# Moving the first layer norm's normalise step from the Vector engine to GpSimd in the attention phase

A Trainium2 kernel in raw Bass, reviewed for correctness before it was run.

## The reference

~~~python
import numpy as np
import jax
import jax.numpy as jnp
def _softmax(x, axis=-1):
    return jax.nn.softmax(x, axis=axis)
def _gelu(x):
    return jax.nn.gelu(x, approximate=True)
def _silu(x):
    return jax.nn.silu(x)
def _sigmoid(x):
    return jax.nn.sigmoid(x)
def _layernorm(x, axis=-1, eps=1e-05):
    m = jnp.mean(x, axis=axis, keepdims=True)
    v = jnp.var(x, axis=axis, keepdims=True)
    return (x - m) / jnp.sqrt(v + eps)
def _scatter_add(tgt, idx, src, axis=0):
    return tgt.at[idx].add(src)
def _segment_sum(src, seg, n):
    return jax.ops.segment_sum(src, seg, n)
kernel_name = 'mk_flamingo_gated_d1_seqx_r4_7540d6'
def setup_inputs(seed: int=0):
    np.random.seed(seed)
    _w = jnp.asarray
    def _rec_inputs():
        import jax
        import jax.numpy as jnp
        _rk = jax.random.key(seed)
        x = 7.22e-05 + 1 * jax.random.normal(jax.random.fold_in(_rk, 1), (64, 128, 512), jnp.float32)
        _lenS = 128 - jax.random.randint(jax.random.fold_in(_rk, 7), (64,), 0, max(1, 128 // 4) + 1, jnp.int32)
        _lenS2 = 128 - jax.random.randint(jax.random.fold_in(_rk, 8), (64,), 0, max(1, 128 // 4) + 1, jnp.int32)
        _ctx_512P = jax.random.normal(jax.random.fold_in(_rk, 11), (64, 16, 128), jnp.float32)
        _ctx_512c = jax.random.dirichlet(jax.random.fold_in(_rk, 511), 0.3 * jnp.ones((16,), jnp.float32), (64, 128))
        _ctx_512t = jnp.einsum('bsk,bkd->bsd', _ctx_512c, _ctx_512P)
        _ctx_512t = _ctx_512t * jax.lax.rsqrt(jnp.mean(jnp.square(_ctx_512t)) + 1e-12) * 0.953939
        ctx_512 = -0.000514642 + 1.00011 * (_ctx_512t + 0.3 * jax.random.normal(jax.random.fold_in(_rk, 611), (64, 128, 128), jnp.float32))
        _g = jax.random.normal(jax.random.fold_in(_rk, 9001), (2, 1), jnp.float32)
        _g = jnp.sign(_g) * jnp.maximum(jnp.abs(_g), 1.0) + (_g == 0) * 1.0
        g_xattn = _g[0]
        g_ffn = _g[1]
        return (x, ctx_512, g_xattn, g_ffn)
    x, ctx_512, g_xattn, g_ffn = _rec_inputs()
    def _L0_xattn_setup():
        import jax, jax.numpy as jnp
        import numpy as np
        import math
        NUM_Q_HEADS = 32
        NUM_KV_HEADS = 8
        key = jax.random.key(seed)
        k1, k2, k3 = jax.random.split(key, 3)
        B, S, E = (2, 512, 512)
        kv_E = NUM_KV_HEADS * (E // NUM_Q_HEADS)
        q = jax.random.normal(k1, (B, S, E), dtype=jnp.float32)
        k = jax.random.normal(k2, (B, S, kv_E), dtype=jnp.float32)
        v = jax.random.normal(k3, (B, S, kv_E), dtype=jnp.float32)
        return {'q': q, 'k': k, 'v': v}
    _L0_xattn_all = _L0_xattn_setup()
    _L0_xattn_in = {k: v for k, v in _L0_xattn_all.items() if k in ()}
    del _L0_xattn_all
    def _L0_ffn_setup():
        import jax, jax.numpy as jnp
        import numpy as np
        B, S, H = (1, 256, 512)
        E, K = (32, 4)
        F, FS = (352, 1408)
        CAP = 64
        def silu(x):
            return x * jax.nn.sigmoid(x)
        key = jax.random.key(seed)
        ks = jax.random.split(key, 9)
        sc = 0.02
        return {'hidden_states': jax.random.normal(ks[0], (B, S, H), jnp.float32), 'Wr': jax.random.normal(ks[1], (H, E), jnp.float32) * sc, 'Wg': jax.random.normal(ks[2], (E, H, F), jnp.float32) * sc, 'Wu': jax.random.normal(ks[3], (E, H, F), jnp.float32) * sc, 'Wd': jax.random.normal(ks[4], (E, F, H), jnp.float32) * sc, 'Wsg': jax.random.normal(ks[5], (H, FS), jnp.float32) * sc, 'Wsu': jax.random.normal(ks[6], (H, FS), jnp.float32) * sc, 'Wsd': jax.random.normal(ks[7], (FS, H), jnp.float32) * sc, 'Wse': jax.random.normal(ks[8], (H, 1), jnp.float32) * sc}
    _L0_ffn_all = _L0_ffn_setup()
    _L0_ffn_in = {k: v for k, v in _L0_ffn_all.items() if k in ('Wr', 'Wg', 'Wu', 'Wd', 'Wsg', 'Wsu', 'Wsd', 'Wse')}
    del _L0_ffn_all
    return {'x': x, 'ctx_512': ctx_512, 'g_xattn': g_xattn, 'g_ffn': g_ffn, 'L0_ffn_Wr': _L0_ffn_in['Wr'], 'L0_ffn_Wg': _L0_ffn_in['Wg'], 'L0_ffn_Wu': _L0_ffn_in['Wu'], 'L0_ffn_Wd': _L0_ffn_in['Wd'], 'L0_ffn_Wsg': _L0_ffn_in['Wsg'], 'L0_ffn_Wsu': _L0_ffn_in['Wsu'], 'L0_ffn_Wsd': _L0_ffn_in['Wsd'], 'L0_ffn_Wse': _L0_ffn_in['Wse']}
def reference(x, ctx_512, g_xattn, g_ffn, L0_ffn_Wr, L0_ffn_Wg, L0_ffn_Wu, L0_ffn_Wd, L0_ffn_Wsg, L0_ffn_Wsu, L0_ffn_Wsd, L0_ffn_Wse):
    import jax
    import jax.numpy as jnp
    def _L0_xattn_ref(q, k, v):
        import jax, jax.numpy as jnp
        import numpy as np
        import math
        NUM_Q_HEADS = 32
        NUM_KV_HEADS = 8
        B, S, E = q.shape
        H, KV = (NUM_Q_HEADS, NUM_KV_HEADS)
        D = E // H
        G = H // KV
        scale = math.sqrt(D)
        qh = q.reshape(B, S, KV, G, D).transpose(0, 2, 3, 1, 4)
        kh = k.reshape(B, S, KV, D).transpose(0, 2, 1, 3)
        vh = v.reshape(B, S, KV, D).transpose(0, 2, 1, 3)
        scores = jnp.einsum('bkgsd,bktd->bkgst', qh, kh) / scale
        weights = jax.nn.softmax(scores, axis=-1)
        out = jnp.einsum('bkgst,bktd->bkgsd', weights, vh)
        return out.transpose(0, 3, 1, 2, 4).reshape(B, S, E)
    def _L0_ffn_ref(hidden_states, Wr, Wg, Wu, Wd, Wsg, Wsu, Wsd, Wse):
        import jax, jax.numpy as jnp
        import numpy as np
        B, S, H = (1, 256, 512)
        E, K = (32, 4)
        F, FS = (352, 1408)
        CAP = 64
        def silu(x):
            return x * jax.nn.sigmoid(x)
        b, s_len, h = hidden_states.shape
        x = hidden_states.reshape(-1, h)
        T = x.shape[0]
        probs = jax.nn.softmax(x @ Wr, axis=-1)
        topw, topi = jax.lax.top_k(probs, K)
        topw = topw / jnp.sum(topw, axis=-1, keepdims=True)
        shared = silu(x @ Wsg) * (x @ Wsu) @ Wsd
        shared = shared * jax.nn.sigmoid(x @ Wse)
        sel = topi.reshape(-1)
        w = topw.reshape(-1)
        tok = jnp.repeat(jnp.arange(T), K)
        oh = jax.nn.one_hot(sel, E, dtype=jnp.int32)
        pos = (jnp.cumsum(oh, axis=0) * oh).sum(-1) - 1
        valid = (pos < CAP).astype(x.dtype)
        posc = jnp.clip(pos, 0, CAP - 1)
        xe = jnp.zeros((E, CAP, h), x.dtype).at[sel, posc].add(x[tok] * valid[:, None])
        g = silu(jnp.einsum('ech,ehf->ecf', xe, Wg))
        u = jnp.einsum('ech,ehf->ecf', xe, Wu)
        ye = jnp.einsum('ecf,efh->ech', g * u, Wd)
        y_pair = ye[sel, posc] * (w * valid)[:, None]
        out = shared.at[tok].add(y_pair)
        return out.reshape(b, s_len, h)
    x = x + jnp.tanh(g_xattn[0]) * _L0_xattn_ref(_layernorm(x, axis=-1), ctx_512, ctx_512)
    x = x + jnp.tanh(g_ffn[0]) * _L0_ffn_ref(_layernorm(x, axis=-1), L0_ffn_Wr, L0_ffn_Wg, L0_ffn_Wu, L0_ffn_Wd, L0_ffn_Wsg, L0_ffn_Wsu, L0_ffn_Wsd, L0_ffn_Wse)
    return x
_drawn_inputs = setup_inputs
def setup_inputs(seed=0):
    import zlib
    import numpy as np
    out = dict(_drawn_inputs(seed))
    spreads = {}
    factors = {'L0_ffn_Wr': 8.0,
     'L0_ffn_Wg': 8.0,
     'L0_ffn_Wu': 8.0,
     'L0_ffn_Wd': 8.0,
     'L0_ffn_Wse': 64.0,
     'L0_ffn_Wsg': 5.636,
     'L0_ffn_Wsu': 5.511,
     'L0_ffn_Wsd': 5.522}
    for name, (base, spread) in spreads.items():
        noise = np.random.default_rng([zlib.crc32(name.encode()), seed]).standard_normal(out[name].shape)
        drawn = base * np.exp(spread * noise) if base else spread * noise
        out[name] = jnp.asarray(drawn.astype(out[name].dtype))
    for name, factor in factors.items():
        out[name] = (out[name] * factor).astype(out[name].dtype)
    return out
~~~

## The kernel before

This version passed the check below.

Parts that the change does not touch are left out, as marked.

~~~python
import concourse.bass as bass
from concourse import mybir
from contextlib import ExitStack
F32 = mybir.dt.float32
F32R = mybir.dt.float32r
U32 = mybir.dt.uint32
I32 = mybir.dt.int32
ALU = mybir.AluOpType
ACT = mybir.ActivationFunctionType
AX = mybir.AxisListType
NB, S, E = 64, 128, 512
NH, NKV, D = 32, 8, 16
G = NH // NKV
KC = E // 128
TOK = NB * S
NE, TOPK, CAP = 32, 4, 64
FE, FS = 352, 1408
FC = FS // 128
EPS = 1e-5
NC = 4
ROW = E + 2 * TOPK
TILE = 512
NT = TOK // TILE
TB = TILE // S
NPAIR = NE // 2
FEC = [(0, 128), (128, 128), (256, FE - 256)]
WCH = FS // (NB // 2)
def wait(eng, sem, value):
    if not isinstance(value, int) or value > 0:
        eng.wait_ge(sem, value)
def alone(eng, sem):
    eng.sem_inc(sem, 1)
class Count:
# ... lines 34 to 61 left out
def build(nc, x, ctx_in, g_xattn, g_ffn, Wr, Wg, Wu, Wd, Wsg, Wsu, Wsd, Wse, out):
    x_t = x
    out_rows = out.rearrange("b s e -> (b s) e")
    xn_dram = nc.dram_tensor("xn_rows", (TOK + 1, ROW), F32, kind="Internal").ap()
    xT_dram = nc.dram_tensor("xn_cols", (KC, 128, TOK), F32, kind="Internal").ap()
    stack = ExitStack()
    with stack:
        def maker(scope):
            def sb(name, shape, dt=F32):
                return scope.enter_context(nc.sbuf_tensor(name, shape, dt))
            def ps(name, shape, dt=F32):
                return scope.enter_context(nc.psum_tensor(name, shape, dt))
            def sem(name):
                return scope.enter_context(nc.semaphore(name))
# ... lines 76 to 86 left out
        WORK = TOK // 4
# ... lines 88 to 92 left out
        with ExitStack() as scope:
            sb, ps, sem = maker(scope)
            xs = [sb(f"xs{i}", [128, E]) for i in range(2)]
            xres = [sb(f"xres{i}", [128, E]) for i in range(2)]
            kv = [sb(f"kv{i}", [128, NKV * D]) for i in range(2)]
            vals = [sb(f"vals{i}", [128, NKV, 32]) for i in range(2)]
            ks = sb("ks", [128, NKV, 64])
            qraw = [sb(f"qraw{i}", [128, E]) for i in range(2)]
            qs = [sb(f"qs{i}", [128, NC, G, 2, 64]) for i in range(2)]
            qt = [sb(f"qt{i}", [128, NC, G * 128], F32R) for i in range(2)]
# ... lines 103 to 113 left out
            st1, st2 = sb("st1", [128, 6]), sb("st2", [128, 6])
            mv1 = [sb(f"mv1_{i}", [128, 2]) for i in range(2)]
            mv2 = [sb(f"mv2_{i}", [128, 2]) for i in range(2)]
            ve1, rs1 = sb("ve1", [128, 1]), sb("rs1", [128, 1])
            ve2, rs2 = sb("ve2", [128, 1]), sb("rs2", [128, 1])
            mhalf = sb("mhalf", [128, 1])
# ... lines 120 to 145 left out
            wr_in, g_in = sem("wr_in"), sem("g_in")
            spare_d, spare_p, spare_s = sem("spare_d"), sem("spare_p"), sem("spare_s")
            consts, tanh_done = sem("consts"), sem("tanh_done")
            pads, id0 = sem("pads"), sem("id0")
            wst_in, whi_done, wlo_done, x_first_in = sem("wst_in"), sem("whi_done"), sem("wlo_done"), sem("x_first_in")
            rs1_done, rs2_done, qraw_done = sem("rs1_done"), sem("rs2_done"), sem("qraw_done")
            top_done, kept = sem("top_done"), sem("kept")
            stat1, stat2 = sem("stat1"), sem("stat2")
            ks_done, qs_done, xn_done = sem("ks_done"), sem("qs_done"), sem("xn_done")
            pool_chain, dve_chain = sem("pool_chain"), sem("dve_chain")
            tq_mm, k_mm, p1_mm, p2_mm = sem("tq_mm"), sem("k_mm"), sem("p1_mm"), sem("p2_mm")
# ... lines 157 to 161 left out
            FIRST, LAST = 5, 61
# ... lines 163 to 185 left out
            def _(sp):
# ... lines 187 to 191 left out
                def load_in(b):
                    wait(sp, qraw_done, b.n - 1)
                    sp.dma_start(xs[b.par][:, :], x_t[b.n]).then_inc(x_in[b.par], 16)
                    wait(sp, ks_done, b.n - 1)
                    sp.dma_start(kv[b.par][:, :], ctx_in[b.n]).then_inc(kv_in[b.par], 16)
                def body(B):
# ... lines 198 to 201 left out
                    for c in range(NC):
# ... lines 203 to 217 left out
                        if c == 1:
# ... lines 219 to 221 left out
                                wait(sp, pv_mm, 2 * (B.n - 1))
                                if isinstance(B.n, int) and B.n < 2:
                                    sp.wait_ge(pads, 4)
                                sp.dma_start(vals[B.par][:, :, 0:D], ctx_in[B.n].rearrange("t (g d) -> t g d", d=D)).then_inc(v_in[B.par], 16)
                            if (B - 3).ok:
                                b = B - 3
                                wait(sp, xnT_done, b.n + 1)
                                alone(sp, spare_s)
                                sp.dma_start(xT_dram[:, :, bass.ts(b.n, 128)].rearrange("k p t -> p k t"), xnT[b.par][:, :, :]).then_inc(xnT_out[b.par], 16)
                        if c == 2 and (B - 2).ok:
                            b = B - 2
                            wait(sp, x2_done, b.n + 1)
                            sp.dma_start(out_rows[bass.ts(b.n, 128), :], x2[b.par][:, :]).then_inc(x2_out[b.par], 16)
                    if weights_load(B):
                        wait(sp, wlo_done, B.pair)
                        alone(sp, spare_s)
                        for w, src in enumerate((Wsg, Wsu)):
                            sp.dma_start(wst[:, w, :, :], src.rearrange("(k p) n -> p k n", p=128)[:, :, bass.ts(B.pair, WCH)]).then_inc(wst_in, 16)
                    if isinstance(B.n, int) and B.n == LAST:
                        for i in range(2):
                            sp.wait_ge(xnT_out[i], 32)
                        sp.dma_start(x_first[:, :, :], xT_dram[:, :, 0:TILE].rearrange("k p t -> p k t")).then_inc(x_first_in, 16)
                iterations(sp, body)
                sp.wait_ge(x_first_in, 16)
                for s in (x2_out, xn_out, xnT_out):
                    for i in range(2):
                        sp.wait_ge(s[i], 16 * (NB // 2))
            @block.gpsimd
            def _(pool):
                nc.gpsimd.memset(ident[:, :], 0.0).then_inc(id0, 1)
                pool.wait_ge(id0, 1)
                nc.gpsimd.affine_select(out=ident[:, :], in_=ident[:, :], compare_op=ALU.not_equal, fill=1.0, base=0,
                                        pattern=[[-1, 128]], channel_multiplier=1).then_inc(consts, 1)
                nc.gpsimd.memset(mhalf[:, :], -0.5).then_inc(id0, 1)
                pool.wait_ge(id0, 2)
                nc.gpsimd.iota(iota_e[:, :], pattern=[[1, NE]], base=0, channel_multiplier=0,
                               allow_small_or_imprecise_dtypes=True).then_inc(id0, 1)
                pool.wait_ge(id0, 3)
                nc.gpsimd.iota(key_of[:, :], pattern=[[-S, NB]], base=TOK, channel_multiplier=-1,
                               allow_small_or_imprecise_dtypes=True).then_inc(id0, 1)
                pool.wait_ge(id0, 4)
                pool.wait_ge(pads, 8)
                chain = Count(pool_chain)
                def inverse_root(b, stat, mv, ve, rs, used, done):
                    pool.wait_ge(stat, b.n + 1)
                    alone(pool, spare_p)
                    chain.inc(nc.gpsimd.tensor_scalar(ve[:, :], mv[b.par][:, 1:2], EPS, None, ALU.add))
                    chain.wait(pool)
                    wait(pool, used, b.n)
                    alone(pool, spare_p)
                    nc.gpsimd.tensor_tensor(rs[:, :], ve[:, :], mhalf[:, :], ALU.pow).then_inc(done, 1)
                def k_stacks(b):
                    pool.wait_ge(kv_in[b.par], 16 * (b.half + 1))
                    wait(pool, k_mm, b.n)
                    alone(pool, spare_p)
                    kin = kv[b.par][:, :].rearrange("p (g d) -> p g d", d=D)
                    nc.gpsimd.tensor_scalar(ks[:, :, 16:32].bitcast(F32R), kin, 1.0, 0.0, ALU.mult, ALU.add)
                    chain.inc(nc.gpsimd.tensor_scalar(ks[:, :, 48:64].bitcast(F32R), kin, 1.0, 0.0, ALU.mult, ALU.add))
                    chain.wait(pool)
                    nc.gpsimd.tensor_tensor(ks[:, :, 32:48], kin, ks[:, :, 16:32], ALU.subtract).then_inc(ks_done, 1)
                def q_stacks(b):
                    pool.wait_ge(qraw_done, b.n + 1)
                    wait(pool, tq_mm, 4 * (b.n - 1))
                    alone(pool, spare_p)
                    def stack(part, g2):
                        return qs[b.par][:, :, :, g2, 16 * part:16 * part + 16]
                    def heads(g2):
                        return qraw[b.par][:, :].rearrange("p (c g i d) -> p c g i d", g=2, i=G, d=D)[:, :, g2, :, :]
                    for part in (1, 2):
                        for g2 in range(2):
                            last = nc.gpsimd.tensor_scalar(stack(part, g2).bitcast(F32R), heads(g2), 1.0, 0.0, ALU.mult, ALU.add)
                    chain.inc(last)
                    chain.wait(pool)
                    for g2 in range(2):
                        last = nc.gpsimd.tensor_tensor(stack(3, g2), heads(g2), stack(1, g2), ALU.subtract)
                    last.then_inc(qs_done, 1)
                def body(B):
                    if isinstance(B.n, int) and B.n == 0:
                        inverse_root(B, stat1, mv1, ve1, rs1, qraw_done, rs1_done)
                        k_stacks(B)
                        q_stacks(B)
                        inverse_root(B + 1, stat1, mv1, ve1, rs1, qraw_done, rs1_done)
                    if (B + 1).ok:
                        k_stacks(B + 1)
                        q_stacks(B + 1)
                    if (B + 2).ok:
                        inverse_root(B + 2, stat1, mv1, ve1, rs1, qraw_done, rs1_done)
                    if (B - 2).ok:
                        inverse_root(B - 2, stat2, mv2, ve2, rs2, xn_done, rs2_done)
                    if weights_split(B):
                        pool.wait_ge(whi_done, B.pair + 1)
                        alone(pool, spare_p)
                        nc.gpsimd.tensor_tensor(w_cols(wgu_l, B.pair), wst_cols, w_cols(wgu_h, B.pair).bitcast(F32), ALU.subtract).then_inc(wlo_done, 1)
                    b = B - 4
                    if b.ok:
                        pool.wait_ge(top_done, b.n + 1)
                        alone(pool, spare_p)
                        nc.gpsimd.tensor_copy(top_val[:, bass.ts(b.n, TOPK)], v8[:, 0:TOPK])
                        nc.gpsimd.tensor_copy(gate_z[:, bass.ts(b.n, 1)], lg[:, NE:NE + 1])
                        nc.gpsimd.tensor_copy(top_idx[:, bass.ts(b.n, TOPK)], idx_f[:, :])
                        nc.gpsimd.tensor_tensor(two_sum[:, :, :], is_top[:, 0:2, :], is_top[:, 2:4, :], ALU.add).then_inc(kept, 1)
                        pool.wait_ge(kept, b.n + 1)
                        alone(pool, spare_p)
                        chain.inc(nc.gpsimd.tensor_tensor(one_sum[:, :], two_sum[:, 0, :], two_sum[:, 1, :], ALU.add))
                        chain.wait(pool)
                        alone(pool, spare_p)
                        nc.gpsimd.tensor_tensor(chosen[:, bass.ts(b.n, 1), :].rearrange("p a e -> p (a e)"), one_sum[:, :],
                                                key_of[:, bass.ts(b.n, 1)].to_broadcast([128, NE]), ALU.mult)
                chain.per_turn = 2 * (1 + 1 + 1 + 1 + 1)
                iterations(pool, body, chain)
            @block.scalar
            def _(act):
                act.wait_ge(g_in, 32)
                nc.scalar.activation(tanh_x[:, :], gx[:, :], ACT.Tanh).then_inc(tanh_done, 1)
                nc.scalar.activation(tanh_f[:, :], gf[:, :], ACT.Tanh).then_inc(tanh_done, 1)
                act.wait_ge(pads, 8)
                def k_evac(b):
                    act.wait_ge(k_mm, b.n + 1)
                    wait(act, p2_mm, 4 * (b.n - 1))
                    nc.scalar.activation(kt[b.par][0:64, :, 0:128], p_pv[0:64, :].rearrange("p (c t) -> p c t", c=NC), ACT.Copy)
                    nc.scalar.activation(kt[b.par][64:128, :, 128:256], p_pv[64:128, :].rearrange("p (c t) -> p c t", c=NC),
                                         ACT.Copy).then_inc(kt_done, 1)
                def q_evac(b, c):
                    act.wait_ge(tq_mm, 4 * b.n + c + 1)
                    wait(act, p2_mm, 4 * (b.n - 2) + c + 1)
                    nc.scalar.activation(qt[b.par][:, c, :], p_tq[:, :], ACT.Copy).then_inc(tq_done, 1)
                def pv_evac(b, s):
                    act.wait_ge(pv_mm, 2 * b.n + s + 1)
                    wait(act, ot_mm, 2 * (b.n - 1) + s + 1)
                    nc.scalar.activation(ot_sb[s][:, :], p_pv[:, :], ACT.Copy).then_inc(pv_done, 1)
                def body(B):
                    if isinstance(B.n, int) and B.n == 0:
                        k_evac(B)
                        q_evac(B, 0)
                    for c in range(NC):
                        b = B - 1
                        if b.ok:
                            act.wait_ge(p2_mm, 4 * b.n + c + 1)
                            wait(act, pv_mm, 2 * (b.n - 1) + c // 2 + 1)
# ... lines 361 to 368 left out
                        if c == 0 and (B - 2).ok:
                            pv_evac(B - 2, 1)
                        if c == 2 and (B - 1).ok:
                            pv_evac(B - 1, 0)
                        if c == 3 and (B + 1).ok:
                            k_evac(B + 1)
                        if c < 3 and B.ok:
                            q_evac(B, c + 1)
                        if c == 3 and (B + 1).ok:
                            q_evac(B + 1, 0)
                        b, cc = (B - 1, 3) if c == 0 else (B, c - 1)
                        if b.ok:
                            act.wait_ge(mt_mm, 4 * b.n + cc + 1)
                            wait(act, mrow_in[cc % 2], 32 * (2 * b.n + cc // 2))
                            nc.scalar.activation(mt[cc % 2][:, :], p_mt[:, :], ACT.Copy).then_inc(mt_done, 1)
                    if weights_split(B):
                        act.wait_ge(wst_in, 32 * (B.pair + 1))
                        nc.scalar.activation(w_cols(wgu_h, B.pair), wst_cols, ACT.Copy).then_inc(whi_done, 1)
                iterations(act, body)
            @block.vector
            def _(dve):
                for i in range(2):
                    nc.vector.memset(vals[i][:, :, 16:32], 0.0).then_inc(pads, 1)
                dve.wait_ge(pads, 2)
                for i in range(2):
                    nc.vector.memset(vals[i][:, :, 16:17], 1.0).then_inc(pads, 1)
                for i in range(2):
                    nc.vector.memset(qs[i][:, :, :, :, 0:16], 0.0).then_inc(pads, 1)
                nc.vector.memset(kt[0][:, :, :].bitcast(F32), 0.0)
                nc.vector.memset(kt[1][:, :, :].bitcast(F32), 0.0).then_inc(pads, 1)
                nc.vector.memset(ks[:, :, 0:16], 0.0).then_inc(dve_chain, 1)
                chain = Count(dve_chain)
                chain.at = 1
                chain.wait(dve)
                nc.vector.memset(ks[:, :, 0:1], 1.0).then_inc(pads, 1)
                dve.wait_ge(id0, 3)
                dve.wait_ge(tanh_done, 2)
                def stats(source, st):
                    chain.inc(nc.vector.bn_stats(st[:, :], source))
                    return chain.value()
                def aggregate(b, st, count, mv, done):
                    dve.wait_ge(dve_chain, count)
                    alone(dve, spare_d)
                    nc.vector.bn_aggr(mv[b.par][:, :], st[:, :]).then_inc(done, 1)
                def stats_x(b):
                    dve.wait_ge(x_in[b.par], 16 * (b.half + 1))
                    return stats(xs[b.par][:, :], st1)
                def layer_norm(b, source, mv, rs, ready, target, done):
                    dve.wait_ge(ready, b.n + 1)
                    nc.vector.tensor_scalar(target[b.par][:, :], source[b.par][:, :], mv[b.par][:, 0:1], rs[:, 0:1],
                                            ALU.subtract, ALU.mult).then_inc(done, 1)
                def norm_x(b):
                    wait(dve, qs_done, b.n - 1)
                    layer_norm(b, xs, mv1, rs1, rs1_done, qraw, qraw_done)
                def p_out():
                    return p_ot[:, :].rearrange("p (i q r) -> p i q r", i=G, q=4)
                def invert_sums(b, s):
                    dve.wait_ge(ot_mm, 2 * b.n + s + 1)
                    chain.inc(nc.vector.reciprocal(rec[:, :].rearrange("p (i q) -> p i q", i=G), p_out()[:, :, :, D]))
                    return chain.value()
                def normalise(b, s, count):
                    dve.wait_ge(dve_chain, count)
                    if s == 0:
                        wait(dve, x2_done, b.n)
                    ov = o_sb[:, 256 * s:256 * s + 256].rearrange("p (q i d) -> p i q d", q=4, i=G)
                    rv = rec[:, :].rearrange("p (i q) -> p i q", i=G).unsqueeze(3).to_broadcast([128, G, 4, D])
                    nc.vector.tensor_tensor(ov, p_out()[:, :, :, 0:D], rv, ALU.mult).then_inc(ot_done, 1)
                def body(B):
                    if isinstance(B.n, int) and B.n == 0:
                        aggregate(B, st1, stats_x(B), mv1, stat1)
                        norm_x(B)
                        aggregate(B + 1, st1, stats_x(B + 1), mv1, stat1)
                    for c in range(NC):
                        if c == 2 and (B - 2).ok:
                            b = B - 2
                            dve.wait_ge(ot_done, 2 * b.n + 2)
                            dve.wait_ge(xres_in[b.par], 16 * (b.half + 1))
                            wait(dve, x2_out[b.par], 16 * b.half)
                            nc.vector.scalar_tensor_tensor(x2[b.par][:, :], o_sb[:, :], tanh_x[:, 0:1], xres[b.par][:, :],
                                                           ALU.mult, ALU.add).then_inc(x2_done, 1)
                        if c == 2 and (B - 4).ok:
                            b = B - 4
                            dve.wait_ge(lg_mm, b.n + 1)
                            wait(dve, kept, b.n)
                            nc.vector.tensor_copy(lg[:, :], p_ot[:, 0:NE + 1]).then_inc(lg_done, 1)
                        if c == 1:
                            if (B - 2).ok:
                                inverted = invert_sums(B - 2, 1)
                            if (B + 2).ok:
                                aggregate(B + 2, st1, x_stats, mv1, stat1)
                            if (B - 2).ok:
                                normalise(B - 2, 1, inverted)
                        if c == 2 and (B - 2).ok:
                            dve.wait_ge(x2_done, (B - 2).n + 1)
                            x2_stats = stats(x2[B.par][:, :], st2)
                        if B.ok:
                            dve.wait_ge(p1_mm, 4 * B.n + c + 1)
                            wait(dve, mt_mm, 4 * B.n + c - 1)
                            nc.vector.tensor_reduce(negmax[c % 2][:, :].rearrange("p (g i) -> p i g", i=G),
                                                    p_max[:, :, :].rearrange("p a (h g t) -> p (a h) g t", g=2, t=128),
                                                    AX.X, ALU.max, negate=True).then_inc(max_done, 1)
                        if c == 0:
                            if (B + 1).ok:
                                norm_x(B + 1)
                            if (B + 2).ok:
                                x_stats = stats_x(B + 2)
                        if c == 2 and (B - 4).ok:
                            dve.wait_ge(lg_done, (B - 4).n + 1)
                            alone(dve, spare_d)
                            chain.inc(nc.vector.max(v8[:, :], lg[:, 0:NE]))
                            top_count = chain.value()
                        if c == 2 and (B - 2).ok:
                            aggregate(B - 2, st2, x2_stats, mv2, stat2)
                        if c == 2 and (B - 4).ok:
                            dve.wait_ge(dve_chain, top_count)
                            alone(dve, spare_d)
                            chain.inc(nc.vector.max_index(i8[:, :], v8[:, :], lg[:, 0:NE]))
                            top_count = chain.value()
                        if c == 3 and (B - 4).ok:
                            dve.wait_ge(dve_chain, top_count)
                            alone(dve, spare_d)
                            chain.inc(nc.vector.tensor_copy(idx_f[:, :], i8[:, 0:TOPK]))
                            top_count = chain.value()
                        if c == 3 and (B - 1).ok:
                            normalise(B - 1, 0, invert_sums(B - 1, 0))
                        if c == 3 and (B - 2).ok:
                            b = B - 2
                            wait(dve, xnT_mm, b.n - 1)
                            wait(dve, xn_out[b.par], 16 * b.half)
                            layer_norm(b, x2, mv2, rs2, rs2_done, xn, xn_done)
                        if c == 3 and (B - 4).ok:
                            dve.wait_ge(dve_chain, top_count)
                            alone(dve, spare_d)
                            nc.vector.tensor_tensor(is_top[:, :, :], iota_e[:, :].unsqueeze(1).to_broadcast([128, TOPK, NE]),
                                                    idx_f[:, :].unsqueeze(2).to_broadcast([128, TOPK, NE]), ALU.is_equal).then_inc(top_done, 1)
                chain.per_turn = 2 * (1 + 1 + 1 + 1 + 1 + 2)
                iterations(dve, body, chain)
            @block.tensor
            def _(pe):
                pe.wait_ge(consts, 1)
                pe.wait_ge(wr_in, 32)
                pe.wait_ge(pads, 8)
                mm, tr = nc.tensor.matmul, nc.tensor.transpose
                def k_cols(b):
                    pe.wait_ge(ks_done, b.n + 1)
                    wait(pe, pv_done, 2 * b.n - 3)
                    for c in range(NC):
                        last = tr(p_pv[:, 128 * c:128 * c + 128], ks[:, 2 * c:2 * c + 2, :].rearrange("p g r -> p (g r)"), ident[:, :])
                    last.then_inc(k_mm, 1)
                def q_cols(b, c):
                    pe.wait_ge(qs_done, b.n + 1)
                    wait(pe, tq_done, 4 * b.n + c)
                    for i in range(G):
                        last = tr(p_tq[:, 128 * i:128 * i + 128], qs[b.par][:, c, i, :, :].rearrange("p g r -> p (g r)"), ident[:, :])
                    last.then_inc(tq_mm, 1)
                def pv(b, s):
                    pe.wait_ge(exp_done, 4 * b.n + 2 * s + 2)
# ... lines 526 to 603 left out
        with ExitStack() as scope:
# ... lines 605 to 652 left out
            ND = len(down_pieces)
# ... lines 654 to 676 left out
            LOOP = (2, NT - 2)
# ... lines 678 to 690 left out
            def _(sp):
# ... lines 692 to 703 left out
                def body(i, pairs):
# ... lines 705 to 740 left out
                    else:
                        sp.wait_ge(add_done, TB * i + TB)
                        sp.dma_start(out_rows[bass.ts(i, TILE), :].rearrange("(j p) n -> p j n", p=128), rows[:, :, :]).then_inc(rows_out, 16)
                        sp.wait_ge(rows_out, 16 * (i + 1))
                        alone(sp, spare_s2)
                tiles(sp, body)
            @block.gpsimd
            def _(pool):
                nc.gpsimd.memset(zeros, 0.0).then_inc(zeros_set, 1)
                nc.gpsimd.memset(eo[:, :], 0.0).then_inc(eo_zero, 1)
                for h in range(2):
                    if h == 0:
                        pool.wait_ge(eo_zero, 1)
                    else:
                        pool.wait_ge(eof_set, 1)
                    nc.gpsimd.iota(e_of[CAP * h:CAP * h + CAP, :], pattern=[[2, NPAIR]], base=h, channel_multiplier=0,
                                   allow_small_or_imprecise_dtypes=True).then_inc(eof_set, 1)
                pool.wait_ge(eof_set, 2)
                for j in range(ND):
                    pool.wait_ge(dhi_done, j + 1)
                    nc.gpsimd.tensor_tensor(down_pieces[j][3], wraw[j % 2][:, 0:down_pieces[j][1]], down_pieces[j][2].bitcast(F32),
                                            ALU.subtract).then_inc(dlo_done, 1)
                pool.wait_ge(route_out, 32)
                pool.wait_ge(slots_done, 1)
                def gather_x(p):
                    wait(pool, xeT_mm, p)
                    wait(pool, cur_w_set, p)
                    alone(pool, spare_p2)
                    nc.gpsimd.tensor_copy(cur_idx[:, :], slot_idx[:, bass.ts(p, 1)]).then_inc(idx_set, 1)
                    pool.wait_ge(idx_set, p + 1)
                    alone(pool, spare_p2)
                    nc.gpsimd.indirect_dma_start(out=xe[:, :], out_offset=None, in_=xn_dram,
                                                 in_offset=bass.IndirectOffsetOnAxis(ap=cur_idx[:, 0:1], axis=0)).then_inc(xe_in, 16)
                def expert(p, rows_before, more):
                    for h in range(2):
                        last = nc.gpsimd.tensor_copy(cur_tok[h][:, :], half_tok[:, h, bass.ts(p, 1)])
                    last.then_inc(cur_set, 1)
                    pool.wait_ge(cur_set, p + 1)
                    pool.wait_ge(rows_out, 16 * rows_before)
                    alone(pool, spare_p2)
                    for h in range(2):
                        nc.gpsimd.indirect_dma_start(out=eo[:, :], out_offset=None, in_=out_rows,
                                                     in_offset=bass.IndirectOffsetOnAxis(ap=cur_tok[h][:, 0:1], axis=0),
                                                     bounds_check=TOK - 1, oob_is_err=False).then_inc(eo_in, 16)
                        if h == 0 and more:
                            gather_x(p + 1)
                        pool.wait_ge(eo_done, 2 * p + h + 1)
                        alone(pool, spare_p2)
                        nc.gpsimd.indirect_dma_start(out=out_rows, out_offset=bass.IndirectOffsetOnAxis(ap=cur_tok[h][:, 0:1], axis=0),
                                                     in_=eo[:, :], in_offset=None,
                                                     bounds_check=TOK - 1, oob_is_err=False).then_inc(eo_out, 16)
                        pool.wait_ge(eo_out, 32 * p + 16 * h + 16)
                        alone(pool, spare_p2)
                gather_x(0)
                expert(0, 1, True)
# ... lines 796 to 841 left out
            def _(dve):
# ... lines 843 to 846 left out
                def split_x(i, source):
                    for k in range(KC):
                        dve.wait_ge(xhi_done, KC * i + k + 1)
                        nc.vector.tensor_tensor(xl[:, k, :], source[:, k, :], xh[:, k, :].bitcast(F32), ALU.subtract).then_inc(xlo_done, 1)
                def route_start():
                    tv = top_val.rearrange("p (b k) -> p b k", k=TOPK)
                    nc.vector.tensor_scalar(zc, gate_z[:, :], -87.0, None, ALU.max)
                    nc.vector.tensor_tensor(dv[:, :, :], tv, tv[:, :, 0:1].to_broadcast([128, NB, TOPK]), ALU.subtract).then_inc(dv_done, 1)
                    nc.vector.tensor_copy(route[:, :, 0:TOPK], top_idx.rearrange("p (b k) -> p b k", k=TOPK))
                def route_weights():
                    dve.wait_ge(ew_done, 2)
                    link(nc.vector.tensor_reduce(wsum, route[:, :, TOPK:2 * TOPK], AX.X, ALU.add))
                    link(nc.vector.reciprocal(wrec, wsum))
                    link(nc.vector.tensor_scalar(wrec, wrec, tanh_f[:, 0:1], None, ALU.mult))
                    nc.vector.tensor_tensor(route[:, :, TOPK:2 * TOPK], route[:, :, TOPK:2 * TOPK],
                                            wrec.unsqueeze(2).to_broadcast([128, NB, TOPK]), ALU.mult).then_inc(route_done, 1)
                    link(nc.vector.tensor_scalar(ez, ez, 1.0, None, ALU.add))
                    link(nc.vector.reciprocal(zc, ez))
                    link(nc.vector.tensor_scalar(gate_s[:, :], zc, tanh_f[:, 0:1], None, ALU.mult))
                def take_eight(r):
                    link(nc.vector.max(first[:, 8 * r:8 * r + 8], keys))
# ... lines 868 to 873 left out
                def route_step(f):
# ... lines 875 to 885 left out
                    if f == 9:
                        for r in range(4, 8):
                            merge_eight(r)
                        nc.vector.tensor_scalar(toks, firsts, -1.0, float(TOK), ALU.mult, ALU.add).then_inc(toks_done, 1)
                    if f == 10:
                        dve.wait_ge(tok_mm, 1)
# ... lines 892 to 897 left out
                def body(i, pairs):
# ... lines 899 to 902 left out
                    for f in range(FC):
                        dve.wait_ge(silu_done, FC * i + f + 1)
                        dve.wait_ge(u_mm, FC * i + f + 1)
                        nc.vector.tensor_tensor(act_f[:, :], p_u[:, :], act_f[:, :], ALU.mult).then_inc(h_done, 1)
                        dve.wait_ge(h_done, FC * i + f + 1)
                        wait(dve, dn_mm, FC * i + max(f - 1, 0))
                        nc.vector.tensor_copy(hr(hh, f)[:, :], act_f[:, :]).then_inc(hh_done, 1)
                        dve.wait_ge(hh_done, FC * i + f + 1)
                        nc.vector.tensor_tensor(hr(hl, f)[:, :], act_f[:, :], hr(hh, f)[:, :].bitcast(F32), ALU.subtract).then_inc(hl_done, 1)
                        if is_first(i):
                            route_step(f)
                        for e in pairs:
                            p = e.p
                            if f == e.gu:
                                dve.wait_ge(esilu_done, p + 1)
                                dve.wait_ge(eu_mm, p + 1)
                                nc.vector.tensor_tensor(eh[:, :], p_x[:, 0:FE], eh[:, :], ALU.mult).then_inc(eh_done, 1)
                                nc.vector.tensor_copy(cur_e[:, :], e_of[:, bass.ts(p, 1)]).then_inc(cur_e_set, 1)
                            if f == e.dn - 1:
# ... lines 922 to 924 left out
                                dve.wait_ge(weq_done, 2 * p + 1)
                                nc.vector.tensor_tensor(weq[:, :], weq[:, :], xe[:, E + TOPK:ROW], ALU.mult).then_inc(weq_done, 1)
                                dve.wait_ge(weq_done, 2 * p + 2)
                                nc.vector.tensor_reduce(cur_w[:, :], weq[:, :], AX.X, ALU.add).then_inc(cur_w_set, 1)
                            if f == e.dn:
                                dve.wait_ge(cur_w_set, p + 1)
                                dve.wait_ge(ed_mm, p + 1)
                                dve.wait_ge(eo_in, 32 * p + 16)
                                nc.vector.scalar_tensor_tensor(eo[:, :], p_x[0:CAP, :], cur_w[0:CAP, 0:1], eo[:, :], ALU.mult, ALU.add).then_inc(eo_done, 1)
                                nc.vector.tensor_scalar(y1, p_x[CAP:2 * CAP, :], cur_w[CAP:2 * CAP, 0:1], None, ALU.mult).then_inc(y_done, 1)
                            if f == e.dn + 2:
                                dve.wait_ge(y_done, p + 1)
# ... lines 937 to 946 left out
                    for j in range(TB):
                        if is_last(i):
                            dve.wait_ge(acc_mm, j + 1)
                        nc.vector.scalar_tensor_tensor(rows[:, j, :], acc[:, j, :], cur_g[:, j:j + 1], rows[:, j, :],
                                                       ALU.mult, ALU.add).then_inc(add_done, 1)
                tiles(dve, body)
            @block.tensor
# ... lines 954 to 1029 left out
_INS = ['x', 'ctx_512', 'g_xattn', 'g_ffn', 'L0_ffn_Wr', 'L0_ffn_Wg', 'L0_ffn_Wu', 'L0_ffn_Wd', 'L0_ffn_Wsg', 'L0_ffn_Wsu',
        'L0_ffn_Wsd', 'L0_ffn_Wse']
_OUTS = [((NB, S, E), 'float32')]
def kernel(**inputs):
# ... lines 1034 to 1039 left out
    for name in _INS:
        a = _np.ascontiguousarray(inputs[name])
        arrays[f"in_{name}_dram"] = a
        args.append(nc.dram_tensor(f"in_{name}_dram", a.shape, _mybir.dt.from_np(a.dtype), kind="ExternalInput").ap())
    for i, (shape, dtype) in enumerate(_OUTS):
        dt = _mybir.dt.from_np(_np.dtype(dtype))
        args.append(nc.dram_tensor(f"out_{i}_dram", shape, dt, kind="ExternalOutput").ap())
# ... lines 1047 to 1051 left out
~~~

## The change

The change takes work off the busy Vector engine by computing `(x - mean) * rstd` for the query input on GpSimd, directly after GpSimd has produced `rs1`. Vector keeps the statistics and the aggregation. GpSimd takes over the write of `qraw` and the increment of `qraw_done`, with the same reuse guard on `qs_done`. The remaining waits of the pipeline are kept as they were.

~~~diff
--- before.py
+++ after.py
@@ -269,8 +269,14 @@
                     chain.wait(pool)
                     wait(pool, used, b.n)
                     alone(pool, spare_p)
                     nc.gpsimd.tensor_tensor(rs[:, :], ve[:, :], mhalf[:, :], ALU.pow).then_inc(done, 1)
+                def norm_x(b):
+                    pool.wait_ge(rs1_done, b.n + 1)
+                    wait(pool, qs_done, b.n - 1)
+                    alone(pool, spare_p)
+                    nc.gpsimd.tensor_scalar(qraw[b.par][:, :], xs[b.par][:, :], mv1[b.par][:, 0:1], rs1[:, 0:1],
+                                            ALU.subtract, ALU.mult).then_inc(qraw_done, 1)
                 def k_stacks(b):
                     pool.wait_ge(kv_in[b.par], 16 * (b.half + 1))
                     wait(pool, k_mm, b.n)
                     alone(pool, spare_p)
@@ -297,16 +303,19 @@
                     last.then_inc(qs_done, 1)
                 def body(B):
                     if isinstance(B.n, int) and B.n == 0:
                         inverse_root(B, stat1, mv1, ve1, rs1, qraw_done, rs1_done)
+                        norm_x(B)
                         k_stacks(B)
                         q_stacks(B)
                         inverse_root(B + 1, stat1, mv1, ve1, rs1, qraw_done, rs1_done)
+                        norm_x(B + 1)
                     if (B + 1).ok:
                         k_stacks(B + 1)
                         q_stacks(B + 1)
                     if (B + 2).ok:
                         inverse_root(B + 2, stat1, mv1, ve1, rs1, qraw_done, rs1_done)
+                        norm_x(B + 2)
                     if (B - 2).ok:
                         inverse_root(B - 2, stat2, mv2, ve2, rs2, xn_done, rs2_done)
                     if weights_split(B):
                         pool.wait_ge(whi_done, B.pair + 1)
@@ -416,11 +425,8 @@
                 def layer_norm(b, source, mv, rs, ready, target, done):
                     dve.wait_ge(ready, b.n + 1)
                     nc.vector.tensor_scalar(target[b.par][:, :], source[b.par][:, :], mv[b.par][:, 0:1], rs[:, 0:1],
                                             ALU.subtract, ALU.mult).then_inc(done, 1)
-                def norm_x(b):
-                    wait(dve, qs_done, b.n - 1)
-                    layer_norm(b, xs, mv1, rs1, rs1_done, qraw, qraw_done)
                 def p_out():
                     return p_ot[:, :].rearrange("p (i q r) -> p i q r", i=G, q=4)
                 def invert_sums(b, s):
                     dve.wait_ge(ot_mm, 2 * b.n + s + 1)
@@ -435,9 +441,8 @@
                     nc.vector.tensor_tensor(ov, p_out()[:, :, :, 0:D], rv, ALU.mult).then_inc(ot_done, 1)
                 def body(B):
                     if isinstance(B.n, int) and B.n == 0:
                         aggregate(B, st1, stats_x(B), mv1, stat1)
-                        norm_x(B)
                         aggregate(B + 1, st1, stats_x(B + 1), mv1, stat1)
                     for c in range(NC):
                         if c == 2 and (B - 2).ok:
                             b = B - 2
@@ -466,13 +471,10 @@
                             wait(dve, mt_mm, 4 * B.n + c - 1)
                             nc.vector.tensor_reduce(negmax[c % 2][:, :].rearrange("p (g i) -> p i g", i=G),
                                                     p_max[:, :, :].rearrange("p a (h g t) -> p (a h) g t", g=2, t=128),
                                                     AX.X, ALU.max, negate=True).then_inc(max_done, 1)
-                        if c == 0:
-                            if (B + 1).ok:
-                                norm_x(B + 1)
-                            if (B + 2).ok:
-                                x_stats = stats_x(B + 2)
+                        if c == 0 and (B + 2).ok:
+                            x_stats = stats_x(B + 2)
                         if c == 2 and (B - 4).ok:
                             dve.wait_ge(lg_done, (B - 4).n + 1)
                             alone(dve, spare_d)
                             chain.inc(nc.vector.max(v8[:, :], lg[:, 0:NE]))
~~~

## The check

The check is the build for the chip, then a run in the instruction-level simulator with its race detector on. The run must end, and the outputs must be finite and agree with the reference within bounds. The ways it can end:

A. it passes
B. a data race: two accesses to the same memory (SBUF, PSUM or DRAM) that nothing orders, a PSUM bank conflict among them
C. a semaphore race: a wait that different increments can meet, or an increment or clear that is not ordered with a wait and can change what the wait sees
D. deadlock or hang: instructions wait on each other for ever, whether the build finds the cycle, the simulator stops, or the run times out
E. NaN or inf turns up in an output or on the way
F. wrong values: finite, but they differ from the reference by more than the check allows
G. a read of memory that was never written or still holds another tile's data, or an access out of bounds
H. the build refuses the kernel: no space, an operand or instruction that the hardware rules do not allow, or a check of the builder such as low-precision accumulation
I. the chip stops the program with an error

## The review, before the run

**Operands of the new `norm_x` (GpSimd).**
- `rs1`: `pool.wait_ge(rs1_done, b.n + 1)` covers the same-engine read after write.
- `mv1` and `xs`: `inverse_root(b)` has already waited for `stat1 >= b+1`. That follows `aggregate(b)`, `stats_x(b)` and the `x_in` wait.
- `qraw[b.par]`: it was last read by `q_stacks(b-2)`. `wait(pool, qs_done, b.n - 1)` covers that, and those stacks come earlier in program order.

These are safe.

**Reuse behind it.**
- `rs1`: the next `inverse_root` waits for `qraw_done >= b.n`, which GpSimd now increments itself, earlier in its own order.
- `ve1`: its previous reader is closed by the `rs1_done` wait.
- `xs[par]`: `load_in(b+2)` waits for `qraw_done >= b+1`, and `norm_x(b)` follows `stats_x(b)` through `stat1`.
- `mv1[par]`: `aggregate(b+2)` on Vector now overwrites a tensor that `norm_x(b)` reads on another engine. `stats_x(b+2)` waits for the load of x(b+2), which waited for `norm_x(b)`. Safe transitively.

**Counts.** There is still one `qraw_done` increment per block: blocks 0 and 1 in the prologue, then `B + 2` in each trip. `norm_x` never touched either chain, so both `per_turn` values hold.

**Deadlock.** The new waits are only on GpSimd's own earlier increments. Vector loses waits and gains none, so a cycle is unlikely.

**Operands and numerics.** The instruction is fp32 SBUF to SBUF with two fp32 [128,1] scalars. The arithmetic is the same and no PSUM is involved.

**What Vector lost.** The old `norm_x` also made Vector wait for `rs1_done`, and that implied `stat1`, meaning `bn_aggr` had finished. `st1` is a single buffer: `bn_stats` writes it and `bn_aggr` reads it.
- Before, the prologue ran stats(0), aggr(0), wait `rs1_done >= 1`, stats(1).
- Before, trip 0 waited for `rs1_done >= 2` before stats(2).

Those waits were the only visible ordering of the `st1` read against the next `st1` write in the first blocks.

After the change the prologue is `aggregate(B, st1, stats_x(B), ...)` directly followed by `aggregate(B + 1, st1, stats_x(B + 1), ...)`. The second `bn_stats` waits only for `x_in[1] >= 16`. `load_in(1)` asks for `qraw_done >= 0`, so it depends on no Vector work. Nothing waits for aggr(0) before `st1` is rewritten.

The same holds for stats(2) against aggr(1). `p1_mm >= 1` and the load of x(2) lead back only to `norm_x(0)`, hence to aggr(0).

Later blocks are covered:
- For stats(3), the `mt_mm >= 2` wait at c = 3 of trip 0 implies the c = 1 reduction, which follows aggr(2).
- From trip 2 on, the `rs2_done`, `ot_done` and `x2_done` waits also close it.

The open pairs are therefore the first two reuses of `st1`, both on one engine and both a write after a read. The Trainium skill's VectorE page says the drain between Vector ops is a start-to-start gap and not a visibility fence. Its measured failures are reads after writes, so a strictly in-order view would let this pair pass.

The kernel itself suggests that the checker is stricter. It waits between two overlapping memsets of `vals`. It uses `dve_chain` between two memsets of `ks`. It guards `o_sb` with `wait(dve, x2_done, b.n)`, where reader and writer are both Vector. Every other visible same-engine reuse has a semaphore path.

**Least trusted place:** `stats_x(B + 1)` after `aggregate(B, ...)` in Vector's prologue, on `st1`. A wait for `stat1 >= b.n` before `bn_stats` would close it. If same-engine writes after reads count as ordered, the version passes.

Chances: A 40, B 50, C 2, D 3, E 1, F 1, G 1, H 2, I 0.

Forecast: B

## The result

The version failed with a data race.

~~~text
RaceCondition: Single-core race (core 0)
WRITE(st1) without proper synchronization with prior op READ(st1) which is DVE instruction #12, but this WRITE is only synchronized with DVE instructions through #11.
Prior Instruction I-1690 : DVE BNStatsAggregate out=[dt.float32@mv1_0_set:[[2, 128], [1, 2]]] in=[dt.float32@st1_set:[[6, 128], [1, 6]]]  update:S[stat1]++1
Current Instruction I-1692 : DVE BNStats wait:S[x_in1]>=16 out=[dt.float32@st1_set:[[6, 128], [1, 6]]] in=[dt.float32@xs1_set:[[512, 128], [1, 512]]]  update:S[dve_chain]++1
~~~

## The repair

A later version passed the same check. Against the failing version:

~~~diff
--- before.py
+++ after.py
@@ -415,18 +415,19 @@
                 def stats(source, st):
                     chain.inc(nc.vector.bn_stats(st[:, :], source))
                     return chain.value()
                 def aggregate(b, st, count, mv, done):
                     dve.wait_ge(dve_chain, count)
                     alone(dve, spare_d)
                     nc.vector.bn_aggr(mv[b.par][:, :], st[:, :]).then_inc(done, 1)
                 def stats_x(b):
                     dve.wait_ge(x_in[b.par], 16 * (b.half + 1))
+                    wait(dve, stat1, b.n)
                     return stats(xs[b.par][:, :], st1)
                 def layer_norm(b, source, mv, rs, ready, target, done):
                     dve.wait_ge(ready, b.n + 1)
                     nc.vector.tensor_scalar(target[b.par][:, :], source[b.par][:, :], mv[b.par][:, 0:1], rs[:, 0:1],
                                             ALU.subtract, ALU.mult).then_inc(done, 1)
                 def p_out():
                     return p_ot[:, :].rearrange("p (i q r) -> p i q r", i=G, q=4)
                 def invert_sums(b, s):
                     dve.wait_ge(ot_mm, 2 * b.n + s + 1)
~~~

## Why

The Vector engine keeps its input statistics in a single buffer, `st1`. `bn_stats` writes it in `stats(xs[b.par][:, :], st1)`, and `nc.vector.bn_aggr(mv[b.par][:, :], st[:, :]).then_inc(done, 1)` reads it. The aggregation of block b-1 must therefore be ordered before the statistics of block b.

No line said so directly. `stats_x` waited only for its load: `dve.wait_ge(x_in[b.par], 16 * (b.half + 1))`. The order came from a wait that existed for something else. In the old prologue `norm_x(B)` stood between the two aggregations on Vector, and through `layer_norm` it executed `dve.wait_ge(ready, b.n + 1)` with `ready` = `rs1_done`.

GpSimd increments `rs1_done` only after `pool.wait_ge(stat, b.n + 1)` with `stat` = `stat1`, and `stat1` is the semaphore that `bn_aggr` increments. Vector's wait for `rs1_done >= 1` thus carried the completion of its own `bn_aggr` back to it.

The change moves `norm_x` to GpSimd, and the wait goes with it. The Vector prologue becomes:

- `bn_stats` of block 0 writes `st1`;
- `bn_aggr` of block 0 waits on `dve_chain`, reads `st1`, writes `mv1_0` and increments `stat1`;
- `bn_stats` of block 1 waits for `x_in1 >= 16` and writes `st1`.

The load behind `x_in1` is not ordered after that `bn_aggr` either. For block 1, `wait(sp, qraw_done, b.n - 1)` asks for zero, which the helper skips.

The message names this pair. The prior operation is `BNStatsAggregate` with output `mv1_0` and input `st1`. The current one is `BNStats` with `wait:S[x_in1]>=16`, reading `xs1`. "Synchronized with DVE instructions through #11" fits a count by hand: ten memsets come first, then `bn_stats` as the eleventh and `bn_aggr` as the twelfth, if waits and semaphore increments are not counted. The last order Vector had established about itself was the `dve_chain` wait, which covers `bn_stats` of block 0 but not the `bn_aggr` after it.

The repair is the one added line in `stats_x`: `wait(dve, stat1, b.n)`. For block 0 it emits nothing. For block 1 it waits for `stat1 >= 1`, which is the aggregation of block 0. For every later block b it waits for the aggregation of block b-1. Only `aggregate` with `mv1` increments `stat1`, once per block and in order, so the threshold names exactly the reader that must finish.

It cannot deadlock. Each `stats_x(b)` after the first follows `aggregate(b-1)` in Vector's own order, either in the prologue or at `c == 1` of the preceding trip.

This is a real ordering of the two accesses and not a silencing of the check. The repair has no other changed line. `norm_x` stays on GpSimd, so moving the arithmetic was not at fault in itself.

The other statistics buffer, `st2`, kept its indirect order. Vector still runs `layer_norm(b, x2, mv2, rs2, rs2_done, xn, xn_done)` at `c == 3`, before the next `bn_stats` into `st2`.

The output names one conflict. Whether `bn_stats` of block 2 against `bn_aggr` of block 1 would also have been reported is not shown. The printed lines suggest that it was open, and the repair's line covers it as well.

## On a chip

Nothing shown establishes harm on a chip. The Trainium skill's VectorE page says that the next op normally does not start until the pipe has emptied, though an op that is not held can start earlier; its measured stale results are reads after writes, while this is a write after a read on one engine. The checker objects because no semaphore proves the order, and no chip run is shown.

## The review in hindsight

The review named the cause and the letter. The deciding step was to ask what Vector lost: "The old `norm_x` also made Vector wait for `rs1_done`, and that implied `stat1`, meaning `bn_aggr` had finished." It then traced `x_in[1] >= 16` back through `load_in(1)` and found that it depends on no Vector work. The tool reported that same pair on `st1`.

Its suggested cure, "A wait for `stat1 >= b.n` before `bn_stats`", is the line the repair added.

The remaining doubt was whether the checker counts a write after a read on one engine as ordered, and A was left at 40 for it. The review had already listed code that speaks to this. `wait(dve, x2_done, b.n)` guards `o_sb`, whose reader and next writer are both on Vector. That is the same kind of pair, and it would have justified a firmer forecast.

## What to carry to other kernels

When an instruction moves to another engine, list the waits that leave the old engine with it, and for each one ask which earlier operations of that engine it proved complete. A single-buffered scratch tensor may have been ordered only through such a round trip over another engine. The race detector in this run required a semaphore path even for a write after a read on one engine. Check whether the writer itself waits on the semaphores that the buffer's earlier readers increment, so that the order does not depend on a neighbouring step staying where it is.
